# A change to a kernel

A Trainium2 kernel in Tile for eight cores. Each change is traced through the code before it is run; then its result is given, and at the end why.

## The inputs

From the reference program:

~~~python
kernel_name = 'mk_decoder_postln_d1_seqx_r4_7a6b06'
~~~

The reference program's inputs, by name, type and shape, before any split over the cores:

~~~text
x: bfloat16 [16, 256, 512]
ctx_2048: bfloat16 [16, 256, 512]
L0_attn_Wq: bfloat16 [512, 512]
L0_attn_Wk: bfloat16 [512, 512]
L0_attn_Wv: bfloat16 [512, 512]
L0_attn_Wo: bfloat16 [512, 512]
L0_attn_lambda_q1: bfloat16 [16]
L0_attn_lambda_k1: bfloat16 [16]
L0_attn_lambda_q2: bfloat16 [16]
L0_attn_lambda_k2: bfloat16 [16]
L0_attn_subln_weight: bfloat16 [32]
L0_xattn_Wq: bfloat16 [256, 256]
L0_xattn_bq: bfloat16 [256]
L0_xattn_Wk: bfloat16 [256, 256]
L0_xattn_bk: bfloat16 [256]
L0_xattn_Wv: bfloat16 [256, 256]
L0_xattn_bv: bfloat16 [256]
L0_xattn_Wo: bfloat16 [256, 256]
L0_xattn_bo: bfloat16 [256]
L0_ffn_W_up: bfloat16 [2048, 512]
L0_ffn_W_gate: bfloat16 [2048, 512]
L0_ffn_W_down: bfloat16 [512, 2048]
~~~

## The kernel

This version passes the check below.

~~~python
import math
import concourse.bass as bass
from concourse import mybir
from concourse.masks import make_identity
AF = mybir.ActivationFunctionType
ALU = mybir.AluOpType
AX = mybir.AxisListType
F32 = mybir.dt.float32
BF = mybir.dt.bfloat16
I32 = mybir.dt.int32
C8 = ("core_a", "core_b", "hbm")
GROUPS = [list(range(8))]
LAMBDA_INIT = 0.8 - 0.6 * math.exp(-0.3 * 12)
def input_shard_spec():
    return {
        "x": (C8, None, None),
        "ctx_2048": (C8, None, None),
        "L0_ffn_W_up": (C8, None),
        "L0_ffn_W_gate": (C8, None),
        "L0_ffn_W_down": (None, C8),
    }
class Kernel:
    def __init__(self, tc, ins, outs, const, work, pt_pool, sc, pv, mm):
        self.tc, self.nc, self.ins, self.outs = tc, tc.nc, ins, outs
        self.const, self.work, self.pt_pool = const, work, pt_pool
        self.sc, self.pv, self.mm = sc, pv, mm
    def load_t(self, name, ap, rows, cols):
        t = self.const.tile([128, cols // 128, rows], BF, name=name)
        self.nc.sync.dma_start_transpose(out=t[:], in_=ap)
        return t
    def setup(self):
        nc, c, ins = self.nc, self.const, self.ins
        self.xT = [None, None]
        self.wu = c.tile([128, 512], BF, name="wu")
        nc.vector.memset(self.wu[:], 0.0)
        lam = c.tile([16, 4], BF, name="lam")
        for i, n in enumerate(("q1", "k1", "q2", "k2")):
            nc.scalar.dma_start(out=lam[:, i:i + 1], in_=ins["L0_attn_lambda_" + n].rearrange("(p o) -> p o", o=1))
        self.xT[0] = self.load_t("xT0", ins["x"][0], 256, 512)
        self.wqT = c.tile([128, 4, 512], BF, name="wqT")
        self.wkT = c.tile([128, 4, 512], BF, name="wkT")
        for lo, hi in ((0, 128), (128, 512)):
            nc.sync.dma_start_transpose(out=self.wqT[:, :, lo:hi], in_=ins["L0_attn_Wq"][lo:hi, :])
            nc.sync.dma_start_transpose(out=self.wkT[:, :, lo:hi], in_=ins["L0_attn_Wk"][lo:hi, :])
            if lo == 0:
                self.wvT = self.load_t("wvT", ins["L0_attn_Wv"][:, :], 512, 512)
        self.xT[1] = self.load_t("xT1", ins["x"][1], 256, 512)
        self.bqk = c.tile([128, 2, 2], BF, name="bqk")
        for i, n in enumerate(("bq", "bk")):
            nc.gpsimd.dma_start(out=self.bqk[:, i, :], in_=ins["L0_xattn_" + n].rearrange("(j p) -> p j", p=128))
        self.bvb = c.tile([128, 256], BF, name="bvb")
        nc.gpsimd.dma_start(out=self.bvb[:], in_=ins["L0_xattn_bv"].rearrange("(o f) -> o f", o=1).partition_broadcast(128))
        subw = c.tile([128, 1], BF, name="subw")
        for q in range(4):
            nc.gpsimd.dma_start(out=subw[32 * q:32 * q + 32, :], in_=ins["L0_attn_subln_weight"].rearrange("(p o) -> p o", o=1))
        self.bo = c.tile([128, 256], BF, name="bo")
        nc.gpsimd.memset(self.bo[:], 0.0)
        nc.gpsimd.dma_start(out=self.bo[0:1, :], in_=ins["L0_xattn_bo"].rearrange("(o f) -> o f", o=1))
        self.ones0 = c.tile([128, 512], BF, name="ones0")
        nc.gpsimd.memset(self.ones0[:], 0.0)
        nc.gpsimd.memset(self.ones0[0:1, :], 1.0)
        self.xn, self.cx = [], []
        for b in range(2):
            self.xn.append(c.tile([128, 2, 512], BF, name=f"xn{b}"))
            self.cx.append(c.tile([128, 2, 512], BF, name=f"cx{b}"))
        self.mask = c.tile([128, 2], F32, name="mask")
        nc.vector.memset(self.mask[:, 0:1], 0.0)
        nc.vector.memset(self.mask[:, 1:2], 1.0)
        for q in range(4):
            nc.vector.memset(self.mask[32 * q:32 * q + 16, 0:1], 1.0)
            nc.vector.memset(self.mask[32 * q:32 * q + 16, 1:2], 0.0)
        self.ident = c.tile([128, 128], BF, name="ident")
        make_identity(nc, self.ident[:])
        self.ones = c.tile([128, 128], F32, name="ones")
        nc.gpsimd.memset(self.ones[:], 1.0)
        self.mhalf = c.tile([128, 2], F32, name="mhalf")
        nc.gpsimd.memset(self.mhalf[:], -0.5)
        self.vA = [c.tile([128, 2, 16, 33], BF, name=f"vA{b}") for b in range(2)]
        self.vX = [c.tile([128, 4, 16, 17], BF, name=f"vX{b}") for b in range(2)]
        for b in range(2):
            nc.gpsimd.memset(self.vA[b][:, :, :, 32:33], 1.0)
            nc.gpsimd.memset(self.vX[b][:, :, :, 16:17], 1.0)
        lp = c.tile([16, 2], F32, name="lp")
        lv = lam[:].rearrange("p (a b) -> p a b", b=2)
        nc.vector.tensor_tensor(lp[:], lv[:, :, 0], lv[:, :, 1], ALU.mult)
        ps = self.mm.tile([128, 512], F32, name="mm")
        nc.tensor.matmul(ps[:, 0:2], self.ones[0:16, :], lp[:], start=True, stop=True)
        self.warm(self.sc.tile([128, 2, 512], F32, name="sc")[:, 0, :], 14)
        le = c.tile([128, 2], F32, name="le")
        nc.scalar.activation(le[:], ps[:, 0:2], AF.Exp)
        self.neglam = c.tile([128, 1], F32, name="neglam")
        nc.vector.scalar_tensor_tensor(self.neglam[:], le[:, 1:2], -LAMBDA_INIT, le[:, 0:1], ALU.add, ALU.subtract)
        self.subw = c.tile([128, 1], F32, name="subwf")
        nc.vector.tensor_scalar(self.subw[:], subw[:], 1.0 - LAMBDA_INIT, None, ALU.mult)
        self.bqkf = c.tile([128, 2, 2], F32, name="bqkf")
        nc.vector.tensor_copy(self.bqkf[:], self.bqk[:])
    def setup_late(self):
        ins = self.ins
        nc, c = self.nc, self.const
        self.woT = self.load_t("woT", ins["L0_attn_Wo"][:, :], 512, 512)
        self.xwqT = self.load_t("xwqT", ins["L0_xattn_Wq"][:, :], 256, 256)
        self.xwkT = self.load_t("xwkT", ins["L0_xattn_Wk"][:, :], 256, 256)
        self.xwvT = self.load_t("xwvT", ins["L0_xattn_Wv"][:, :], 256, 256)
        self.xwoT = self.load_t("xwoT", ins["L0_xattn_Wo"][:, :], 256, 256)
        for t, n, b in ((self.xn, "x", 0), (self.cx, "ctx_2048", 0), (self.xn, "x", 1), (self.cx, "ctx_2048", 1)):
            nc.sync.dma_start(out=t[b][:], in_=ins[n][b].rearrange("(a p) e -> p a e", p=128))
        self.raw = c.tile([128, 3, 1024], BF, name="raw")
        for i, (n, rows, cols) in enumerate((("up", 256, 512), ("gate", 256, 512), ("down", 512, 256))):
            nc.sync.dma_start_transpose(
                out=self.raw[:, i, :].rearrange("p (k r) -> p k r", r=rows), in_=ins["L0_ffn_W_" + n][:, :])
    def ffn_weights(self):
        tc, nc, c = self.tc, self.nc, self.const
        junk = c.tile([128, 1024], BF, name="junk")
        part = c.tile([128, 3], F32, name="part")
        for i in range(3):
            nc.vector.scalar_tensor_tensor(junk[:], self.raw[:, i, :], -1.0, self.raw[:, i, :], ALU.mult, ALU.max, accum_out=part[:, i:i + 1])
            yield 0, 2
        ps = self.mm.tile([128, 512], F32, name="mm")
        nc.tensor.matmul(ps[:, 0:3], self.ones[:], part[:], start=True, stop=True)
        mine = c.tile([128, 8], F32, name="mine")
        nc.vector.memset(mine[:], 0.0)
        nc.vector.tensor_copy(mine[:, 0:3], ps[:, 0:3])
        every = c.tile([128, 8, 8], F32, name="every")
        with tc.collective(replica_groups=GROUPS, shared_outs=[every[:]], sems=1) as cc:
            n = cc.remote_dma_broadcast_einops(every[:], mine[:], remote_sem=cc.sems[0], repeat="R p f -> S p R f")
            cc.wait_inc(cc.sems[0], n, acquire=[every[:]])
        tot = c.tile([128, 8], F32, name="tot")
        nc.vector.tensor_reduce(tot[:], every[:].rearrange("p r f -> p f r"), AX.X, ALU.add)
        s = c.tile([128, 3], F32, name="s")
        nc.vector.tensor_scalar(s[:], tot[:, 0:3], 1.0 / (2048 * 512), 1e-8, ALU.mult, ALU.add)
        thr = c.tile([128, 2, 3], F32, name="thr")
        nc.vector.tensor_scalar(thr[:, 0, :], s[:], 0.5, None, ALU.mult)
        nc.vector.tensor_scalar(thr[:, 1, :], s[:], -0.5, None, ALU.mult)
        self.hsu = thr[:, 0, 0:1]
        cs = c.tile([128, 1], F32, name="cs")
        nc.vector.tensor_tensor(cs[:], thr[:, 0, 0:1], s[:, 1:2], ALU.mult)
        self.cs = c.tile([128, 1], F32, name="cs2")
        nc.vector.tensor_tensor(self.cs[:], cs[:], s[:, 2:3], ALU.mult)
        yield 100, 4
        q = self.raw
        for i in range(3):
            nc.vector.tensor_scalar(junk[:], q[:, i, :], thr[:, 0, i:i + 1], None, ALU.is_gt)
            nc.vector.tensor_scalar(q[:, i, :], q[:, i, :], thr[:, 1, i:i + 1], None, ALU.is_lt)
            nc.vector.tensor_tensor(q[:, i, :], junk[:], q[:, i, :], ALU.subtract)
            yield 0, 2
        self.wg = c.tile([128, 8, 3, 1024], BF, name="wg")
        with tc.collective(replica_groups=GROUPS, shared_outs=[self.wg[:]], sems=1) as cc:
            n = cc.remote_dma_broadcast_einops(self.wg[:], q[:], remote_sem=cc.sems[0], repeat="R p a f -> S p R a f")
            cc.wait_inc(cc.sems[0], n, acquire=[self.wg[:]])
        yield 0, 0
    def rsqrt(self, v, n):
        nc, w = self.nc, self.work
        y = w.tile([128, n], F32, name=f"rs_y{n}")
        t = w.tile([128, n], F32, name=f"rs_t{n}")
        if n <= 2:
            nc.gpsimd.tensor_tensor(y[:], v, self.mhalf[:, 0:n], ALU.pow)
            return y
        nc.vector.tensor_scalar(t[:].bitcast(I32), v.bitcast(I32), 1, None, ALU.logical_shift_right)
        nc.vector.tensor_scalar(y[:].bitcast(I32), t[:].bitcast(I32), -1.0, float(0x5F3759DF), ALU.mult, ALU.add)
        for _ in range(3):
            nc.vector.tensor_tensor(t[:], y[:], y[:], ALU.mult)
            nc.vector.scalar_tensor_tensor(t[:], t[:], -0.5, v, ALU.mult, ALU.mult)
            nc.vector.scalar_tensor_tensor(y[:], t[:], 1.5, y[:], ALU.add, ALU.mult)
        return y
    def layernorm(self, ps, out):
        nc, w = self.nc, self.work
        st = w.tile([128, 6], F32, name="ln_st")
        mv = w.tile([128, 2], F32, name="ln_mv")
        ve = w.tile([128, 1], F32, name="ln_ve")
        nc.vector.bn_stats(st[:], ps)
        nc.vector.bn_aggr(mv[:], st[:])
        nc.vector.tensor_scalar(ve[:], mv[:, 1:2], 1e-5, None, ALU.add)
        r = self.rsqrt(ve[:], 1)
        yield
        nc.vector.tensor_scalar(out, ps, mv[:, 0:1], r[:, 0:1], ALU.subtract, ALU.mult)
    def a_proj_qk(self, b, j):
        nc, c = self.nc, self.const
        xT = self.xT[b]
        for which, wT in (("q", self.wqT), ("k", self.wkT)):
            ps = self.mm.tile([128, 512], F32, name="mm")
            for k in range(4):
                nc.tensor.matmul(ps[:, 0:256], wT[:, k, j * 128:j * 128 + 128], xT[:, k, :], start=k == 0, stop=k == 3)
            if which == "q":
                t = c.tile([128, 2, 256], BF, name=f"qA{b}{j}")
                for s in range(2):
                    nc.vector.tensor_scalar(t[:, s, :], ps[:, 0:256], self.mask[:, s:s + 1], None, ALU.mult)
                self.qA[b, j] = t
            else:
                t = c.tile([128, 256], BF, name=f"kA{b}{j}")
                nc.vector.tensor_copy(t[:], ps[:, 0:256])
                self.kA[b, j] = t
            yield 440, 0
    def a_proj_v(self, b):
        nc = self.nc
        for st in range(2):
            ps = self.mm.tile([128, 512], F32, name="mm")
            for k in range(4):
                nc.tensor.matmul(ps[:], self.xT[b][:, k, st * 128:st * 128 + 128], self.wvT[:, k, :], start=k == 0, stop=k == 3)
            nc.vector.tensor_copy(self.vA[b][:, st, :, 0:32], ps[:].rearrange("p (h e) -> p h e", e=32))
            yield 860, 0
    def warm(self, ps, n):
        for _ in range(n):
            self.nc.tensor.matmul(ps, self.wu[:, 0:128], self.wu[:], start=True, stop=True)
    def a_steps(self, b):
        nc, w = self.nc, self.work
        at = self.const.tile([128, 2, 16, 32], BF, name=f"at{b}")
        ms = self.const.tile([128, 2, 16], F32, name=f"ms{b}")
        self.at[b], self.ms[b] = at, ms
        def pv_work(j, qp, pT):
            o = self.pv.tile([128, 2, 2, 2, 33], F32, name="pv")
            for tt in range(2):
                for hh in range(2):
                    h = 4 * j + 2 * qp + hh
                    for s in range(2):
                        for st in range(2):
                            nc.tensor.matmul(o[:, tt, hh, s, :], pT[:, st, hh, s, tt * 128:tt * 128 + 128],
                                             self.vA[b][:, st, h, :], start=st == 0, stop=st == 1)
                if tt == 0:
                    yield
            h0 = 4 * j + 2 * qp
            r = w.tile([128, 2, 2, 2], F32, name="a_r")
            nc.vector.reciprocal(r[:], o[:, :, :, :, 32])
            a2 = w.tile([128, 2, 2, 32], F32, name="a_2")
            a1 = w.tile([128, 2, 2, 32], F32, name="a_1")
            rr = [r[:, :, :, s:s + 1].broadcast_to([128, 2, 2, 32]) for s in range(2)]
            nc.vector.scalar_tensor_tensor(a2[:], o[:, :, :, 1, 0:32], self.neglam[:, 0:1], rr[1], ALU.mult, ALU.mult)
            nc.vector.tensor_tensor(a1[:], o[:, :, :, 0, 0:32], rr[0], ALU.mult)
            nc.vector.tensor_tensor(at[:, :, h0:h0 + 2, :], a1[:], a2[:], ALU.add)
            sq = w.tile([128, 2, 2, 32], F32, name="a_sq")
            nc.gpsimd.tensor_tensor(sq[:], at[:, :, h0:h0 + 2, :], at[:, :, h0:h0 + 2, :], ALU.mult)
            yield
            nc.vector.tensor_reduce(ms[:, :, h0:h0 + 2], sq[:], AX.X, ALU.add)
            self.a_done[b] += 1
        for j in range(4):
            for qp in range(2):
                q, kk = self.qA[b, j], self.kA[b, j]
                pT = self.pt_pool.tile([128, 2, 2, 2, 256], BF, name="pT")
                for st in range(2):
                    sc = self.sc.tile([128, 2, 512], F32, name="sc")
                    self.warm(sc[:, 0, :], self.spare)
                    for hh in range(2):
                        r = 32 * (2 * qp + hh)
                        nc.tensor.matmul(sc[:, hh, :], kk[r:r + 32, st * 128:st * 128 + 128],
                                         q[r:r + 32].rearrange("p s t -> p (s t)"), start=True, stop=True, tile_position=(r, 0))
                    nc.scalar.activation(pT[:, st].rearrange("p h s t -> p (h s t)"), sc[:].rearrange("p h t -> p (h t)"), AF.Exp, scale=0.25)
                    yield
                self.pv_queue.append(pv_work(j, qp, pT))
    def a_post(self, b):
        nc, w = self.nc, self.work
        at, ms = self.at[b], self.ms[b]
        if b == 0:
            nc.gpsimd.tensor_scalar(self.woT[:], self.woT[:], self.subw[:, 0:1], None, ALU.mult)
        aT = self.const.tile([128, 4, 256], BF, name="aT")
        for half in range(2):
            while self.a_done[b] < 4 * half + 4:
                yield 0, 1
            m = w.tile([128, 2, 8], F32, name="a_ms")
            nc.vector.tensor_scalar(m[:], ms[:, :, 8 * half:8 * half + 8], 1.0 / 32, 1e-5, ALU.mult, ALU.add)
            r = self.rsqrt(m[:].rearrange("p a h -> p (a h)"), 16)
            an = w.tile([128, 2, 256], BF, name="an")
            nc.vector.tensor_tensor(an[:].rearrange("p a (h e) -> p a h e", e=32), at[:, :, 8 * half:8 * half + 8, :],
                                    r[:].rearrange("p (a h) -> p a h", a=2).unsqueeze(3).broadcast_to([128, 2, 8, 32]), ALU.mult)
            yield 0, 2
            pt = self.mm.tile([128, 2, 256], BF, name="mm")
            for tt in range(2):
                for k in range(2):
                    nc.tensor.transpose(pt[:, k, tt * 128:tt * 128 + 128], an[:, tt, k * 128:k * 128 + 128], self.ident[:])
            nc.vector.tensor_copy(aT[:, 2 * half:2 * half + 2, :], pt[:])
            yield 280, 1
        x1 = self.const.tile([128, 2, 512], BF, name=f"x1{b}")
        self.x1[b] = x1
        for tt in range(2):
            ps = self.mm.tile([128, 512], F32, name="mm")
            nc.tensor.matmul(ps[:], self.ident[:], self.xn[b][:, tt, :], start=True, stop=False)
            for k in range(4):
                nc.tensor.matmul(ps[:], aT[:, k, tt * 128:tt * 128 + 128], self.woT[:, k, :], start=False, stop=k == 3)
            fin = self.layernorm(ps[:], x1[:, tt, :])
            next(fin)
            yield 1100, 1
            next(fin, None)
        yield 0, 1
        yield from self.x_q(b)
        self.x_ready[b] = True
    def x_kv(self, b):
        nc, c = self.nc, self.const
        cx = self.cx[b]
        for j in range(2):
            ps = self.mm.tile([128, 512], F32, name="mm")
            for k in range(2):
                nc.tensor.matmul(ps[:], self.xwkT[:, k, j * 128:j * 128 + 128], cx[:, k, :], start=k == 0, stop=k == 1)
            t = c.tile([128, 512], BF, name=f"kX{b}{j}")
            nc.vector.tensor_scalar(t[:], ps[:], self.bqkf[:, 1, j:j + 1], None, ALU.add)
            self.kX[b, j] = t
            yield 430, 0
        for st in range(4):
            ps = self.mm.tile([128, 512], F32, name="mm")
            for k in range(2):
                nc.tensor.matmul(ps[:, 0:256], cx[:, k, st * 128:st * 128 + 128], self.xwvT[:, k, :], start=k == 0, stop=k == 1)
            nc.vector.tensor_tensor(self.vX[b][:, st, :, 0:16], ps[:, 0:256].rearrange("p (h e) -> p h e", e=16),
                                    self.bvb[:].rearrange("p (h e) -> p h e", e=16), ALU.add)
            yield 220, 0
    def x_q(self, b):
        nc = self.nc
        for j in range(2):
            ps = self.mm.tile([128, 512], F32, name="mm")
            for k in range(2):
                nc.tensor.matmul(ps[:], self.xwqT[:, k, j * 128:j * 128 + 128], self.x1[b][:, k, :], start=k == 0, stop=k == 1)
            t = self.const.tile([128, 2, 512], BF, name=f"qX{b}{j}")
            for s in range(2):
                nc.vector.tensor_scalar(t[:, s, :], ps[:], self.bqkf[:, 0, j:j + 1], self.mask[:, s:s + 1], ALU.add, ALU.mult)
            self.qX[b, j] = t
            yield 430, 0
    def x_steps(self, b):
        nc, w = self.nc, self.work
        on = self.const.tile([128, 4, 2, 4, 2, 16], BF, name=f"at{b}")
        self.on[b] = on
        state = {}
        def pv_work(j, par, qp, pT):
            if qp == 0:
                state["o"] = self.pv.tile([128, 4, 4, 17], F32, name="pv")
            o = state["o"]
            for hh in range(2):
                qd = 2 * qp + hh
                h = 8 * j + 2 * qd + par
                for tt in range(4):
                    for st in range(4):
                        nc.tensor.matmul(o[:, tt, qd, :], pT[:, st, hh, tt * 128:tt * 128 + 128], self.vX[b][:, st, h, :],
                                         start=st == 0, stop=st == 3)
                    if tt % 2 == 1 and (hh, tt) != (1, 3):
                        yield
            if qp == 1:
                r = w.tile([128, 4, 4], F32, name="x_r")
                nc.vector.reciprocal(r[:], o[:, :, :, 16])
                nc.vector.tensor_tensor(on[:, :, j, :, par, :], o[:, :, :, 0:16], r[:].unsqueeze(3).broadcast_to([128, 4, 4, 16]), ALU.mult)
                self.x_done[b] += 1
            yield
        for j in range(2):
            for par in range(2):
                for qp in range(2):
                    kk, q = self.kX[b, j], self.qX[b, j]
                    pT = self.pt_pool.tile([128, 4, 2, 512], BF, name="pT")
                    for st in range(4):
                        sc = self.sc.tile([128, 2, 512], F32, name="sc")
                        self.warm(sc[:, 0, :], self.spare)
                        for hh in range(2):
                            r = 32 * (2 * qp + hh)
                            nc.tensor.matmul(sc[:, hh, :], kk[r:r + 32, st * 128:st * 128 + 128], q[r:r + 32, par, :],
                                             start=True, stop=True, tile_position=(r, 0))
                        nc.scalar.activation(pT[:, st].rearrange("p h t -> p (h t)"), sc[:].rearrange("p h t -> p (h t)"), AF.Exp, scale=0.25)
                        yield
                    self.pv_queue.append(pv_work(j, par, qp, pT))
    def x_post(self, b):
        nc, w = self.nc, self.work
        on, x1 = self.on[b], self.x1[b]
        oT = w.tile([128, 2, 512], BF, name="tT")
        onf = on[:].rearrange("p t j q a e -> p t (j q a e)")
        for j in range(2):
            while self.x_done[b] < 2 * j + 2:
                yield 0, 1
            pt = self.mm.tile([128, 512], BF, name="mm")
            for tt in range(4):
                nc.tensor.transpose(pt[:, tt * 128:tt * 128 + 128], onf[:, tt, j * 128:j * 128 + 128], self.ident[:])
            nc.vector.tensor_copy(oT[:, j, :], pt[:])
            yield 280, 1
        x2 = self.const.tile([128, 2, 512], BF, name=f"x2{b}")
        self.x2[b] = x2
        x2T = w.tile([128, 4, 256], BF, name="tT")
        for ot in range(2):
            ps = self.mm.tile([128, 512], F32, name="mm")
            nc.tensor.matmul(ps[:], self.bo[:, ot * 128:ot * 128 + 128], self.ones0[:], start=True, stop=False)
            nc.tensor.matmul(ps[:], self.ident[:], x1[:, ot, :], start=False, stop=False)
            for k in range(2):
                nc.tensor.matmul(ps[:], self.xwoT[:, k, ot * 128:ot * 128 + 128], oT[:, k, :], start=False, stop=k == 1)
            fin = self.layernorm(ps[:], x2[:, ot, :])
            next(fin)
            yield 860, 1
            next(fin, None)
        yield 0, 1
        for tt in range(2):
            pt = self.mm.tile([128, 4, 128], BF, name="mm")
            for k in range(4):
                nc.tensor.transpose(pt[:, k, :], x2[:, tt, k * 128:k * 128 + 128], self.ident[:])
            nc.vector.tensor_copy(x2T[:, :, tt * 128:tt * 128 + 128], pt[:])
        self.x2T[b] = x2T
        yield 560, 1
    def ffn(self, b):
        nc, w = self.nc, self.work
        x2, x2T = self.x2[b], self.x2T[b]
        hT = self.const.tile([128, 16, 256], BF, name="hT")
        for R in range(8):
            if self.tail:
                pair = self.sc.tile([128, 2, 512], F32, name="sc")
                pg_t = self.mm.tile([128, 512], F32, name="mm")
                pu, pg = pair[:, 0, :], pg_t[:]
            else:
                pu_t = self.mm.tile([128, 512], F32, name="mm")
                pg_t = self.mm.tile([128, 512], F32, name="mm")
                pu, pg = pu_t[:], pg_t[:]
            for i, p in ((0, pu), (1, pg)):
                wv = self.wg[:, R, i, :].rearrange("p (k r) -> p k r", r=256)
                for half in range(2):
                    for k in range(4):
                        nc.tensor.matmul(p[:, half * 256:half * 256 + 256], wv[:, k, half * 128:half * 128 + 128], x2T[:, k, :],
                                         start=k == 0, stop=k == 3)
                    if half == 0:
                        yield 440, 0
                if i == 0:
                    th = w.tile([128, 512], F32, name="th")
                    nc.scalar.activation(th[:], pu, AF.Tanh, scale=self.hsu)
                    a = w.tile([128, 512], F32, name="silu")
                    nc.vector.scalar_tensor_tensor(a[:], th[:], 1.0, pu, ALU.add, ALU.mult)
                else:
                    nc.vector.scalar_tensor_tensor(hT[:, 2 * R:2 * R + 2, :].rearrange("p a t -> p (a t)"), pg, self.cs[:, 0:1], a[:], ALU.mult, ALU.mult)
                yield 440, 0
        for tt in range(2):
            ps = self.mm.tile([128, 512], F32, name="mm")
            nc.tensor.matmul(ps[:], self.ident[:], x2[:, tt, :], start=True, stop=False)
            for et in range(16):
                wd = self.wg[:, et // 2, 2, :].rearrange("p (a d) -> p a d", a=2)
                nc.tensor.matmul(ps[:], hT[:, et, tt * 128:tt * 128 + 128], wd[:, et % 2, :], start=False, stop=et == 15)
                if et % 2 == 1 and et != 15:
                    yield 430, 0
            y = w.tile([128, 512], BF, name="y")
            fin = self.layernorm(ps[:], y[:])
            next(fin)
            yield 430, 0
            next(fin, None)
            self.send(b, tt, y)
    def run(self):
        self.qA, self.kA, self.at, self.ms, self.x1, self.kX, self.qX, self.on, self.x2, self.x2T = ({} for _ in range(10))
        self.pv_queue = []
        self.a_done, self.x_done, self.x_ready = [0, 0], [0, 0], [False, False]
        self.tail = False
        self.spare = 0
        def drain(g):
            for _ in g:
                pass
        slot = 0
        budget = 0
        bg = []
        def turn(ns):
            nonlocal budget
            budget = min(budget + ns, ns + 400)
            for e in list(bg):
                if callable(e[1]):
                    if e[0] > slot or not e[2]():
                        continue
                    e[1] = e[1]()
                while budget > 0 and e[0] <= slot:
                    r = next(e[1], None)
                    if r is None:
                        bg.remove(e)
                        break
                    budget -= r[0]
                    e[0] = max(e[0], slot + r[1])
                if budget <= 0:
                    break
            self.spare = max(0, min(ns, budget)) // 213
        def pv_chunk():
            while self.pv_queue:
                if next(self.pv_queue[0], "end") == "end":
                    self.pv_queue.pop(0)
                    continue
                break
        yes = lambda: True
        drain(self.a_proj_qk(0, 0))
        bg += [
            [1, lambda: self.a_proj_qk(0, 1), yes],
            [1, lambda: self.a_proj_qk(0, 2), yes],
            [1, lambda: self.a_proj_qk(0, 3), yes],
            [5, lambda: self.a_proj_qk(1, 0), yes],
            [5, lambda: self.a_proj_v(1), yes],
            [9, lambda: self.a_post(0), lambda: self.a_done[0] >= 4],
            [5, lambda: self.a_proj_qk(1, 1), yes],
            [5, lambda: self.x_kv(0), yes],
            [5, lambda: self.a_proj_qk(1, 2), yes],
            [5, lambda: self.a_proj_qk(1, 3), yes],
            [25, lambda: self.a_post(1), lambda: self.a_done[1] >= 4],
            [26, lambda: self.ffn_weights(), yes],
            [34, lambda: self.x_kv(1), yes],
            [40, lambda: self.x_post(0), lambda: self.x_done[0] >= 2],
            [40, lambda: self.ffn(0), lambda: 0 in self.x2T],
            [76, lambda: self.x_post(1), lambda: self.x_done[1] >= 2],
            [76, lambda: self.ffn(1), lambda: 1 in self.x2T],
        ]
        for steps, ready in ((self.a_steps(0), lambda: True), (self.a_steps(1), lambda: (1, 0) in self.kA),
                             (self.x_steps(0), lambda: self.x_ready[0]), (self.x_steps(1), lambda: self.x_ready[1])):
            while not ready():
                pv_chunk()
                turn(800)
                if self.spare:
                    self.warm(self.sc.tile([128, 2, 512], F32, name="sc")[:, 0, :], self.spare)
                slot += 1
            for _ in steps:
                if slot == 1:
                    drain(self.a_proj_v(0))
                pv_chunk()
                turn(450)
                slot += 1
        self.tail = True
        while self.pv_queue or bg:
            if self.pv_queue:
                drain(self.pv_queue.pop(0))
            turn(900)
            slot += 1
    def send(self, b, tt, y):
        tc, nc = self.tc, self.nc
        yg = self.work.tile([128, 8, 512], BF, name="yg")
        with tc.collective(replica_groups=GROUPS, shared_outs=[yg[:]], sems=1) as cc:
            n = cc.remote_dma_broadcast_einops(yg[:], y[:], remote_sem=cc.sems[0], repeat="R p f -> S p R f")
            cc.wait_inc(cc.sems[0], n, acquire=[yg[:]])
        out = self.outs[0].rearrange("(r b) (a p) e -> b a p r e", b=2, p=128)
        nc.sync.dma_start(out=out[b, tt], in_=yg[:])
def kernel(tc, ins, outs):
    nc = tc.nc
    P = bass.MemoryType.PSUM
    with (
        nc.allow_non_contiguous_dma("small parameter vectors"),
        tc.tile_pool(name="const", bufs=1) as const,
        tc.tile_pool(name="work", bufs=2) as work,
        tc.tile_pool(name="pt", bufs=3) as pt_pool,
        tc.tile_pool(name="sc", bufs=2, space=P) as sc,
        tc.tile_pool(name="pv", bufs=2, space=P) as pv,
        tc.tile_pool(name="mm", bufs=2, space=P) as mm,
    ):
        k = Kernel(tc, ins, outs, const, work, pt_pool, sc, pv, mm)
        E = mybir.EngineType
        with tc.manual_schedule(engines={E.PE, E.Activation, E.DVE, E.Pool}):
            k.setup()
            k.setup_late()
            k.run()
~~~

## The check

Each version is built for the chip and then run in the instruction-level simulator with its race detector on. The run must end, and the outputs must be finite and agree with the reference within bounds. A version can fail by a data race, a semaphore race, a deadlock, NaN or inf, wrong values, a read of memory that it has not written, or a refusal by the build. The simulator fills memory that was never written with NaN and refuses most reads of bytes that still belong to an earlier tile. Tile gives a tile its slot at its first write; tiles of one tag take their slots in the order in which the code first writes them, while other ready work may be reordered; a deadlock over slots is found when the kernel is built. The race detector takes semaphore waits and drains, with what follows from them, as order. Queue order serves between TensorE's matmuls and transposes, except in the row-tile case below; on another engine it does not order a compute instruction's write after an earlier compute instruction's read, whatever the distance. It also counts as data races, when nothing orders them, two engines on one PSUM bank and 32-partition quadrant, reads included; two matmuls from different row tiles of one tiling mode into one bank and quadrant; and two Pool instructions in which different Q7 cores both read or both write the same 16 partitions, the cores being counted from each operand's start partition. A wait on an engine's compute instruction covers its earlier compute instructions. Most reads of SBUF or PSUM bytes last written under another tensor's name are refused, padding included.

## Change 1, to the kernel above

~~~diff
--- before.py
+++ after.py
@@ -37,8 +37,8 @@
         for i, n in enumerate(("q1", "k1", "q2", "k2")):
             nc.scalar.dma_start(out=lam[:, i:i + 1], in_=ins["L0_attn_lambda_" + n].rearrange("(p o) -> p o", o=1))
         self.xT[0] = self.load_t("xT0", ins["x"][0], 256, 512)
-        self.wqT = c.tile([128, 4, 512], BF, name="wqT")
-        self.wkT = c.tile([128, 4, 512], BF, name="wkT")
+        wqk = c.tile([128, 8, 512], BF, name="wqk")
+        self.wqT, self.wkT = wqk[:, 0:4, :], wqk[:, 4:8, :]
         for lo, hi in ((0, 128), (128, 512)):
             nc.sync.dma_start_transpose(out=self.wqT[:, :, lo:hi], in_=ins["L0_attn_Wq"][lo:hi, :])
             nc.sync.dma_start_transpose(out=self.wkT[:, :, lo:hi], in_=ins["L0_attn_Wk"][lo:hi, :])
@@ -76,10 +76,14 @@
         self.mhalf = c.tile([128, 2], F32, name="mhalf")
         nc.gpsimd.memset(self.mhalf[:], -0.5)
         self.vA = [c.tile([128, 2, 16, 33], BF, name=f"vA{b}") for b in range(2)]
-        self.vX = [c.tile([128, 4, 16, 17], BF, name=f"vX{b}") for b in range(2)]
+        self.vX = [c.tile([128, 4, 16, 32], BF, name=f"vX{b}") for b in range(2)]
         for b in range(2):
             nc.gpsimd.memset(self.vA[b][:, :, :, 32:33], 1.0)
-            nc.gpsimd.memset(self.vX[b][:, :, :, 16:17], 1.0)
+            nc.gpsimd.memset(self.vX[b][:], 0.0)
+        self.onesX = c.tile([128, 2, 32], BF, name="onesX")
+        nc.vector.memset(self.onesX[:], 0.0)
+        for par in range(2):
+            nc.vector.memset(self.onesX[:, par, 16 * par:16 * par + 16], 1.0)
         lp = c.tile([16, 2], F32, name="lp")
         lv = lam[:].rearrange("p (a b) -> p a b", b=2)
         nc.vector.tensor_tensor(lp[:], lv[:, :, 0], lv[:, :, 1], ALU.mult)
@@ -110,10 +114,10 @@
                 out=self.raw[:, i, :].rearrange("p (k r) -> p k r", r=rows), in_=ins["L0_ffn_W_" + n][:, :])
     def ffn_weights(self):
         tc, nc, c = self.tc, self.nc, self.const
-        junk = c.tile([128, 1024], BF, name="junk")
+        junk = self.work.tile([128, 512], F32, name="th")[:].bitcast(BF)
         part = c.tile([128, 3], F32, name="part")
         for i in range(3):
-            nc.vector.scalar_tensor_tensor(junk[:], self.raw[:, i, :], -1.0, self.raw[:, i, :], ALU.mult, ALU.max, accum_out=part[:, i:i + 1])
+            nc.vector.scalar_tensor_tensor(junk, self.raw[:, i, :], -1.0, self.raw[:, i, :], ALU.mult, ALU.max, accum_out=part[:, i:i + 1])
             yield 0, 2
         ps = self.mm.tile([128, 512], F32, name="mm")
         nc.tensor.matmul(ps[:, 0:3], self.ones[:], part[:], start=True, stop=True)
@@ -139,9 +143,9 @@
         yield 100, 4
         q = self.raw
         for i in range(3):
-            nc.vector.tensor_scalar(junk[:], q[:, i, :], thr[:, 0, i:i + 1], None, ALU.is_gt)
+            nc.vector.tensor_scalar(junk, q[:, i, :], thr[:, 0, i:i + 1], None, ALU.is_gt)
             nc.vector.tensor_scalar(q[:, i, :], q[:, i, :], thr[:, 1, i:i + 1], None, ALU.is_lt)
-            nc.vector.tensor_tensor(q[:, i, :], junk[:], q[:, i, :], ALU.subtract)
+            nc.vector.tensor_tensor(q[:, i, :], junk, q[:, i, :], ALU.subtract)
             yield 0, 2
         self.wg = c.tile([128, 8, 3, 1024], BF, name="wg")
         with tc.collective(replica_groups=GROUPS, shared_outs=[self.wg[:]], sems=1) as cc:
@@ -213,7 +217,7 @@
                     h = 4 * j + 2 * qp + hh
                     for s in range(2):
                         for st in range(2):
-                            nc.tensor.matmul(o[:, tt, hh, s, :], pT[:, st, hh, s, tt * 128:tt * 128 + 128],
+                            nc.tensor.matmul(o[:, tt, hh, s, :], pT[st][:, hh, s, tt * 128:tt * 128 + 128],
                                              self.vA[b][:, st, h, :], start=st == 0, stop=st == 1)
                 if tt == 0:
                     yield
@@ -234,15 +238,16 @@
         for j in range(4):
             for qp in range(2):
                 q, kk = self.qA[b, j], self.kA[b, j]
-                pT = self.pt_pool.tile([128, 2, 2, 2, 256], BF, name="pT")
+                pT = []
                 for st in range(2):
+                    pT.append(self.pt_pool.tile([128, 2, 2, 256], BF, name="pT"))
                     sc = self.sc.tile([128, 2, 512], F32, name="sc")
                     self.warm(sc[:, 0, :], self.spare)
                     for hh in range(2):
                         r = 32 * (2 * qp + hh)
                         nc.tensor.matmul(sc[:, hh, :], kk[r:r + 32, st * 128:st * 128 + 128],
                                          q[r:r + 32].rearrange("p s t -> p (s t)"), start=True, stop=True, tile_position=(r, 0))
-                    nc.scalar.activation(pT[:, st].rearrange("p h s t -> p (h s t)"), sc[:].rearrange("p h t -> p (h t)"), AF.Exp, scale=0.25)
+                    nc.scalar.activation(pT[st][:].rearrange("p h s t -> p (h s t)"), sc[:].rearrange("p h t -> p (h t)"), AF.Exp, scale=0.25)
                     yield
                 self.pv_queue.append(pv_work(j, qp, pT))
     def a_post(self, b):
@@ -296,8 +301,10 @@
             ps = self.mm.tile([128, 512], F32, name="mm")
             for k in range(2):
                 nc.tensor.matmul(ps[:, 0:256], cx[:, k, st * 128:st * 128 + 128], self.xwvT[:, k, :], start=k == 0, stop=k == 1)
-            nc.vector.tensor_tensor(self.vX[b][:, st, :, 0:16], ps[:, 0:256].rearrange("p (h e) -> p h e", e=16),
-                                    self.bvb[:].rearrange("p (h e) -> p h e", e=16), ALU.add)
+            hv = lambda ap: ap.rearrange("p (h a e) -> p h a e", a=2, e=16)
+            vv = self.vX[b][:, st].rearrange("p (h a) e -> p h a e", a=2)
+            for par in range(2):
+                nc.vector.tensor_tensor(vv[:, :, par, 16 * par:16 * par + 16], hv(ps[:, 0:256])[:, :, par, :], hv(self.bvb[:])[:, :, par, :], ALU.add)
             yield 220, 0
     def x_q(self, b):
         nc = self.nc
@@ -312,56 +319,53 @@
             yield 430, 0
     def x_steps(self, b):
         nc, w = self.nc, self.work
-        on = self.const.tile([128, 4, 2, 4, 2, 16], BF, name=f"at{b}")
-        self.on[b] = on
+        oT = self.const.tile([128, 2, 512], BF, name="oT")
+        self.oT[b] = oT
         state = {}
-        def pv_work(j, par, qp, pT):
-            if qp == 0:
-                state["o"] = self.pv.tile([128, 4, 4, 17], F32, name="pv")
-            o = state["o"]
-            for hh in range(2):
-                qd = 2 * qp + hh
-                h = 8 * j + 2 * qd + par
-                for tt in range(4):
-                    for st in range(4):
-                        nc.tensor.matmul(o[:, tt, qd, :], pT[:, st, hh, tt * 128:tt * 128 + 128], self.vX[b][:, st, h, :],
-                                         start=st == 0, stop=st == 3)
-                    if tt % 2 == 1 and (hh, tt) != (1, 3):
+        def pv_work(j, par, pTs):
+            if par == 0:
+                state["o"] = self.pv.tile([128, 512], F32, name="pv")
+                state["s"] = self.pv.tile([128, 512], F32, name="pv")
+                for k in "os":
+                    nc.tensor.matmul(state[k][:], self.wu[:, 0:128], self.wu[:], start=True, stop=False)
+            for st in range(4):
+                for k in "os":
+                    for qd in range(4):
+                        h = 8 * j + 2 * qd + par
+                        lhsT = self.vX[b][:, st, h, :] if k == "o" else self.onesX[:, par, :]
+                        nc.tensor.matmul(state[k][32 * qd:32 * qd + 32, :], lhsT, pTs[qd // 2][st][:, qd % 2, :],
+                                         start=False, stop=par == 1 and st == 3, tile_position=(0, 32 * qd))
+                    if (st, k) != (3, "s"):
                         yield
-            if qp == 1:
-                r = w.tile([128, 4, 4], F32, name="x_r")
-                nc.vector.reciprocal(r[:], o[:, :, :, 16])
-                nc.vector.tensor_tensor(on[:, :, j, :, par, :], o[:, :, :, 0:16], r[:].unsqueeze(3).broadcast_to([128, 4, 4, 16]), ALU.mult)
-                self.x_done[b] += 1
+            if par == 1:
+                r = w.tile([128, 512], F32, name="th")
+                nc.vector.reciprocal(r[:], state["s"][:])
+                nc.vector.tensor_tensor(oT[:, j, :], state["o"][:], r[:], ALU.mult)
+                self.x_done[b] += 2
             yield
         for j in range(2):
             for par in range(2):
+                pTs = []
                 for qp in range(2):
                     kk, q = self.kX[b, j], self.qX[b, j]
-                    pT = self.pt_pool.tile([128, 4, 2, 512], BF, name="pT")
+                    pTs.append([])
                     for st in range(4):
+                        pT = self.pt_pool.tile([128, 2, 512], BF, name="pT")
+                        pTs[qp].append(pT)
                         sc = self.sc.tile([128, 2, 512], F32, name="sc")
-                        self.warm(sc[:, 0, :], self.spare)
                         for hh in range(2):
                             r = 32 * (2 * qp + hh)
                             nc.tensor.matmul(sc[:, hh, :], kk[r:r + 32, st * 128:st * 128 + 128], q[r:r + 32, par, :],
                                              start=True, stop=True, tile_position=(r, 0))
-                        nc.scalar.activation(pT[:, st].rearrange("p h t -> p (h t)"), sc[:].rearrange("p h t -> p (h t)"), AF.Exp, scale=0.25)
+                        nc.scalar.activation(pT[:].rearrange("p h t -> p (h t)"), sc[:].rearrange("p h t -> p (h t)"), AF.Exp, scale=0.25)
+                        if (qp, st) == (1, 0):
+                            self.pv_queue.append(pv_work(j, par, pTs))
                         yield
-                    self.pv_queue.append(pv_work(j, par, qp, pT))
     def x_post(self, b):
         nc, w = self.nc, self.work
-        on, x1 = self.on[b], self.x1[b]
-        oT = w.tile([128, 2, 512], BF, name="tT")
-        onf = on[:].rearrange("p t j q a e -> p t (j q a e)")
-        for j in range(2):
-            while self.x_done[b] < 2 * j + 2:
-                yield 0, 1
-            pt = self.mm.tile([128, 512], BF, name="mm")
-            for tt in range(4):
-                nc.tensor.transpose(pt[:, tt * 128:tt * 128 + 128], onf[:, tt, j * 128:j * 128 + 128], self.ident[:])
-            nc.vector.tensor_copy(oT[:, j, :], pt[:])
-            yield 280, 1
+        oT, x1 = self.oT[b], self.x1[b]
+        while self.x_done[b] < 4:
+            yield 0, 1
         x2 = self.const.tile([128, 2, 512], BF, name=f"x2{b}")
         self.x2[b] = x2
         x2T = w.tile([128, 4, 256], BF, name="tT")
@@ -427,7 +431,7 @@
             next(fin, None)
             self.send(b, tt, y)
     def run(self):
-        self.qA, self.kA, self.at, self.ms, self.x1, self.kX, self.qX, self.on, self.x2, self.x2T = ({} for _ in range(10))
+        self.qA, self.kA, self.at, self.ms, self.x1, self.kX, self.qX, self.oT, self.x2, self.x2T = ({} for _ in range(10))
         self.pv_queue = []
         self.a_done, self.x_done, self.x_ready = [0, 0], [0, 0], [False, False]
         self.tail = False
@@ -505,7 +509,7 @@
             slot += 1
     def send(self, b, tt, y):
         tc, nc = self.tc, self.nc
-        yg = self.work.tile([128, 8, 512], BF, name="yg")
+        yg = self.const.tile([128, 8, 512], BF, name="wqk")
         with tc.collective(replica_groups=GROUPS, shared_outs=[yg[:]], sems=1) as cc:
             n = cc.remote_dma_broadcast_einops(yg[:], y[:], remote_sem=cc.sems[0], repeat="R p f -> S p R f")
             cc.wait_inc(cc.sems[0], n, acquire=[yg[:]])
@@ -518,7 +522,7 @@
         nc.allow_non_contiguous_dma("small parameter vectors"),
         tc.tile_pool(name="const", bufs=1) as const,
         tc.tile_pool(name="work", bufs=2) as work,
-        tc.tile_pool(name="pt", bufs=3) as pt_pool,
+        tc.tile_pool(name="pt", bufs=12) as pt_pool,
         tc.tile_pool(name="sc", bufs=2, space=P) as sc,
         tc.tile_pool(name="pv", bufs=2, space=P) as pv,
         tc.tile_pool(name="mm", bufs=2, space=P) as mm,
~~~

### Trace

1. The hunks, in order.
 - `wqk` [128,8,512] replaces `wqT` and `wkT`, which become views of it.
 - `vX` widens to 32 columns per head and is zeroed; `onesX` is new.
 - `junk` moves to tag `th` of `work`, as a bitcast view.
 - `pT` becomes one tile per `st` in `a_steps` (1024 bf16).
 - `x_kv` writes two head parities into shifted columns.
 - `x_steps` produces `oT` directly, using two `pv` banks `o` and `s`, column tiles and a reciprocal into tag `th`.
 - `x_post` loses its transposes.
 - `run` renames `on` to `oT`.
 - `send` puts `yg` on const tag `wqk`.
 - `pt` goes from 3 to 12 buffers.

2. `wqk`. Four transposing DMAs on sync write columns lo:hi of planes 0-3 and 4-7, so with 0:128 and 128:512 every element is written under the name `wqk`. `wT[:, k, j * 128:j * 128 + 128]` reads the right plane. The last read is in `a_proj_qk(1, 3)`, long before the first `send`.

3. `yg` on tag `wqk`, one slot. Could another core's broadcast land in `wqk` while it is still read? `shared_outs=[yg[:]]` hands the tile to the collective, and `yg` gets its slot only after the release of `wqk`. The second `send` waits for the output DMA of the first, which needs only the first broadcast. Pool's queue then holds broadcast 2 behind the finished receive of 1 on all cores. Nothing earlier waits on anything later, so no cycle forms. [128,8,512] bf16 is 8192 bytes for both tenants.

4. `junk`. [128,512] fp32 seen as bf16 is [128,1024], the size of `self.raw[:, i, :]`. Each read of it in `ffn_weights` follows the `is_gt` write of the same trip.

5. Can `junk` starve the `th` tag, which has two buffers? The first users after it are the reciprocal tiles of `x_steps(0)`. With a_steps in slots 0-15 and 16-31, `x_steps(0)` starts near slot 32. Its first `r` comes near slot 51 and its second near 67. `ffn_weights` starts at 26 at the earliest, and its yields (2+2+2+4+2+2) place the last `junk` use about 14 slots after the start. `a_post(1)` stands before it in `bg` and costs about 3600 ns against 450 per slot, so a late start near 46 ends near 60. The first `r` takes the second buffer, and the next comes after `junk` is done. Free-pool reuse would relax this further. Closed.

6. `pT` in `a_steps`: `pT[st][:, hh, s, ...]` indexes [128,2,2,256], as the old `pT[:, st, hh, s, ...]` did. The list is rebuilt for each `qp` and passed as an argument, so late generators see their own.

7. `pt` slots: 12 of 2 KiB equal the old 3 of 8 KiB. In `x_steps` each (j, par) writes eight tiles. The queue entry is added at (qp,st)=(1,0), step 4, and `pv_chunk` runs eight chunks, at steps 4 to 11. Chunk 3 (`st`=1, `o`) runs at step 6, when `pTs[1][1]` (step 5) exists. Chunk 7 (`st`=3) runs at step 10, after step 7. No list index is early, and the ready loop runs only when all lists are full. The ninth `next` ends and goes on to the next entry, appended at step 12, so lag does not grow.

8. Slot cycle in `pt`? Tile 8m+3 is freed at chunk 8, step 3 of the next batch, and tile 8m+15 is first written at step 7 of that batch. Tile 8m+7 frees at the same step 3, and its successor 12 later comes in batch m+2. About seven tiles are live at most. Closed.

9. PSUM. `sc` 2×2 banks, `pv` 2, `mm` 2: eight. `o` and `s` each fill one bank and use both `pv` slots. The pair for j=1 starts with the `self.wu` matmul, which waits for DVE's reads of the j=0 pair. Those reads are emitted earlier, in the `par == 1` branch.

10. Does accumulation start clean? The `wu` matmul has `start=True` over [128,512] with zero weights, so it writes 0 and sets the bits in all four quadrants. All later ones have `start=False` and add. The Trainium skill's PSUM page says `first_mm` clears the bank's bits over written quadrants; no other such matmul enters these banks until the pair is read. The matmuls have K=128, `tile_position=(0, 32 * qd)` and output partitions 32qd to 32qd+31. They are column tiles of one row tile, and the tensor-engine page has the column tile follow the output's start partition. No row-tile conflict arises.

11. Head arithmetic. h = 8j+2qd+par has parity par, and `vX` holds v in columns 16par..16par+15, zeros elsewhere from the memset. Output partition 32qd+16par+e equals 16(h-8j)+e, the old (q a e) order after transpose. `onesX[:, par]` puts each head's sum on the same 16 rows. Both parities cover 32 rows, so no divisor is 0. For h=15: j=1, qd=3, par=1, rows 112-127.

12. `x_kv`: `hv(ps[:, 0:256])[:, :, par, :]` is [128,8,16], as are the bias view and output. One PSUM input, bf16 SBUF output. Pool's zeroing covers the whole tile, the columns of DVE's writes included, so Tile orders them.

13. Normalisation: `reciprocal` reads only `s`; `tensor_tensor` reads `o` in PSUM and `r` in SBUF. One PSUM input each, legal for VectorE.

14. `oT`, const, one slot, two batches. Could batch 1's first write wait for reads not yet issued? `x_done[0]` reaches 4 near slot 68, then `x_post(0)` issues its `oT` matmuls within a few slots at 860 ns each. Batch 1's first `oT` write is near slot 83 or later. The order holds on every in-order engine.

15. `x_post`: starting at `x_done >= 2`, it loops on `yield 0, 1` until 4, and the increments are 2 per j. Removing the transposes drops only `mm` use; `oT[:, k, ...]` keeps its shape.

16. Space: `yg` gives back 16 KiB, `vX` takes 3840 bytes, `oT` 2 KiB, so the total falls.

17. Weighing: no fault was found on any place. The riskiest new access is the `start=False` column-tile matmul into `state[k]`, closed by `nc.tensor.matmul(state[k][:], self.wu[:, 0:128], self.wu[:], start=True, stop=False)`. Next is the `th`/`oT` timing, closed by the slot counts. The forecast is a pass.

Verdict before the run: it passes the check (chance of passing: 79 in 100).

### Result

The version passed the check.

## Why change 1 passed

A near version deadlocked:

~~~text
concourse.bass_interp.DeadlockException: Deadlock detected!
Tile pT_1305 (needed by I-1309, InstActivation from kernel.py::358) is waiting for a slot of tag 'pT' (without tag= or offset=, a tile's tag is its name) of pool 'pt' (bufs=3); all of that tag's slots are held by pT_1082, pT_1187, pT_1247.
Tile sc_1325 (needed by I-1326, InstMatmult from kernel.py::356) is waiting for a slot of tag 'sc' (without tag= or offset=, a tile's tag is its name) of pool 'sc' (bufs=2); all of that tag's slots are held by sc_1306, sc_1317.
If the tiles on a line above must be live at the same time, raise bufs= for their tag or give some of them another tag.
[cut]
~~~

From that version to this one (the hunks that bear on the fault; 5 others are left out):

~~~diff
--- before.py
+++ after.py
@@ -333,5 +334,5 @@
                         h = 8 * j + 2 * qd + par
                         lhsT = self.vX[b][:, st, h, :] if k == "o" else self.onesX[:, par, :]
-                        nc.tensor.matmul(state[k][32 * qd:32 * qd + 32, :], lhsT, pTs[qd // 2][:, st, qd % 2, :],
+                        nc.tensor.matmul(state[k][32 * qd:32 * qd + 32, :], lhsT, pTs[qd // 2][st][:, qd % 2, :],
                                          start=False, stop=par == 1 and st == 3, tile_position=(0, 32 * qd))
                     if (st, k) != (3, "s"):
@@ -348,7 +349,8 @@
                 for qp in range(2):
                     kk, q = self.kX[b, j], self.qX[b, j]
-                    pT = self.pt_pool.tile([128, 4, 2, 512], BF, name="pT")
-                    pTs.append(pT)
+                    pTs.append([])
                     for st in range(4):
+                        pT = self.pt_pool.tile([128, 2, 512], BF, name="pT")
+                        pTs[qp].append(pT)
                         sc = self.sc.tile([128, 2, 512], F32, name="sc")
                         for hh in range(2):
@@ -356,7 +358,8 @@
                             nc.tensor.matmul(sc[:, hh, :], kk[r:r + 32, st * 128:st * 128 + 128], q[r:r + 32, par, :],
                                              start=True, stop=True, tile_position=(r, 0))
-                        nc.scalar.activation(pT[:, st].rearrange("p h t -> p (h t)"), sc[:].rearrange("p h t -> p (h t)"), AF.Exp, scale=0.25)
+                        nc.scalar.activation(pT[:].rearrange("p h t -> p (h t)"), sc[:].rearrange("p h t -> p (h t)"), AF.Exp, scale=0.25)
+                        if (qp, st) == (1, 0):
+                            self.pv_queue.append(pv_work(j, par, pTs))
                         yield
-                self.pv_queue.append(pv_work(j, par, pTs))
     def x_post(self, b):
         nc, w = self.nc, self.work
@@ -520,5 +523,5 @@
         tc.tile_pool(name="const", bufs=1) as const,
         tc.tile_pool(name="work", bufs=2) as work,
-        tc.tile_pool(name="pt", bufs=3) as pt_pool,
+        tc.tile_pool(name="pt", bufs=12) as pt_pool,
         tc.tile_pool(name="sc", bufs=2, space=P) as sc,
         tc.tile_pool(name="pv", bufs=2, space=P) as pv,
~~~

The place most likely to break was the life of the `pT` tiles across batches in `x_steps`.

The near version wrote one [128,4,2,512] tile per `qp`, `bufs=3`, and queued `pv_work` only after both were complete. Its first chunk then runs after step 8, counted from the batch's start, and its last after step 15. Both tiles are read up to `st` 3. Yet step 12 first writes the next batch's second tile, the fourth live one. In the message, activation I-1309 waits for pT_1305, with all three slots held (by the step count, two old tiles and one new). sc_1306 and sc_1317 then fill `sc`, matmul I-1326 waits for sc_1325, and the remaining `pv_work` matmuls stand behind it on TensorE.

The passing version makes one tile per `st`, with `bufs=12`, and queues at `if (qp, st) == (1, 0):`. Chunk 2 runs after step 5 and frees the two `st` 0 tiles, and each second chunk frees two more. Chunk 8 runs after step 11. At most six tiles of `x_steps` are live.

The rule, from the message and the code: where `manual_schedule` fixes the engines' order, a slot must not depend on reads that the code emits, on their engine, behind work that waits for the write needing that slot. The simulator's pass settles nothing about the chip.

The trace in hindsight. Step 8 decided it, with step 7's chunk schedule.

Step 3's "Pool's queue then holds broadcast 2 behind the finished receive" does not come from `cc.wait_inc` itself, which by default executes nothing and holds no engine; this core's later accesses to `yg` wait for the count. Its conclusion rests on collective handshakes not printed.

Step 8's "About seven tiles are live at most" should be six: each pair of steps adds two, then a chunk frees two, leaving four.

Steps 1 and 15 overstate the loss of transposes: `x_post` keeps those of `x2`, and the ones removed take their two `nc.vector.tensor_copy(oT[:, j, :], pt[:])` copies with them, not only `mm` use.

Step 17 ranked the `start=False` matmuls riskiest, while the near run shows it was slot life. Step 5's "Free-pool reuse would relax this further" agrees with the message, in which a tile waits with all of its tag's slots held; its slot numbers were estimates. The result settles the doubts of steps 3, 5 and 14 for this build and the simulator.

To carry over. When a consumer queued in chunks reads several tiles of one tag, count live tiles step by step against the chunk that reads each last: where `manual_schedule` fixes the engines' order, the code must not emit that read, on its engine, behind work that waits for the write that needs its slot.
